# A change to a kernel

A Trainium2 kernel in raw Bass. Each change is traced through the code before it is run; then its result is given, and at the end why.

## The inputs

From the reference program:

~~~python
kernel_name = 'mk_flamingo_gated_d1_seqx_r4_92a3e9'
~~~

The reference program's inputs, by name, type and shape:

~~~text
x: float32 [16, 128, 1024]
ctx_4096: float32 [16, 128, 1024]
g_xattn: float32 [1]
g_ffn: float32 [1]
L0_xattn_Wq: float32 [128, 128]
L0_xattn_bq: float32 [128]
L0_xattn_Wk: float32 [128, 128]
L0_xattn_bk: float32 [128]
L0_xattn_Wv: float32 [128, 128]
L0_xattn_bv: float32 [128]
L0_xattn_Wo: float32 [128, 128]
L0_xattn_bo: float32 [128]
L0_ffn_gate_w: int32 [1024, 3584]
L0_ffn_gate_z: int32 [8, 3584]
L0_ffn_gate_s: float32 [8, 3584]
L0_ffn_up_w: int32 [1024, 3584]
L0_ffn_up_z: int32 [8, 3584]
L0_ffn_up_s: float32 [8, 3584]
L0_ffn_down_w: int32 [3584, 1024]
L0_ffn_down_z: int32 [28, 1024]
L0_ffn_down_s: float32 [28, 1024]
~~~

## The kernel

This version passes the check below. Parts that the changes do not touch are left out, as marked.

~~~python
import concourse.bass as bass
from concourse import mybir
from contextlib import ExitStack
def flamingo_layer(nc, x_in, ctx_in, g_xattn, g_ffn, WqT, bq, WkT, bk, WvT, bv, WoT, bo,
                   gate_w, gate_z, gate_s, up_w, up_z, up_s, down_w, down_z, down_s, out):
    fp32, fp16, bf16, i32 = mybir.dt.float32, mybir.dt.float16, mybir.dt.bfloat16, mybir.dt.int32
    ALU, ACT, AX = mybir.AluOpType, mybir.ActivationFunctionType, mybir.AxisListType
    P = 128
    B, C, T = x_in.shape
    HEADS, WIN = 8, 16
    HD = C // HEADS
    PAD = WIN // 2
    QB = 32
    KW = QB + WIN
    NJ = T // QB
    HG = 4
    GC = HG * HD
    S = 4
    JQ = NJ // S
    V1 = 2 * HD + 1
    VS = 64
    JJ = P // QB
    JG = JQ // JJ
    HALF = 512
    EPS = 1e-5
    MASKED = -1e30
    VW = P // QB
    NV = T // P
    F = gate_w.shape[1]
    NK = T // P
    SC = 2
    NC = F // (P * SC)
    ROWS = B * C
    TB = 1024
    NT = ROWS // TB
    TT = TB // P
    NQT = NT * SC
    QU = 3 * NK
    NU = NQT * QU
    QG = 2 * NK
    QS = QG - 2
    NCT = T // P
    LAG = NK + 3
    FIRST_LATE = NQT * NK - LAG
    LATE_DVE = (FIRST_LATE + 2, FIRST_LATE + 5, FIRST_LATE + 9, FIRST_LATE + 10)
    D_DVE, D_DMA = (7,), (0, 3, 5)
    XS = 256.0
    KH = NK // 2
    NGU = 4 * SC
    ND = 2 * SC
    NPC = NGU + ND
    ctx = ExitStack()
    with ctx:
        def sb(name, shape, dt, stack=ctx):
            return stack.enter_context(nc.sbuf_tensor(name, shape, dt))
        def sem(name):
            return ctx.enter_context(nc.semaphore(name))
# ... lines 58 to 63 left out
        def as_rows(b, n=1):
            return xT[:, b:b + n].rearrange("p b h k r -> p (b h k r)").bitcast(fp32)
        def columns(n):
            return as_rows(TT, TT).rearrange("p (b t) -> p b t", b=TT)[:, :, n * P:(n + 1) * P]
        gu_stage, d_stage = as_rows(B - 4, 4), as_rows(B - 5)
        att = ExitStack()
        ct = sb("ct", [P, T], fp32, att)
        k_hl = sb("k_hl", [P, 2, T], fp16, att)
        vn_hl = sb("vn_hl", [P, NV, HEADS, V1], fp16, att)
        rows = [sb("row0", [P, T], fp32, att)]
        q_hl = [sb("q_hl0", [P, 2, T], fp16, att)]
        km = [sb("km0", [P, 2, HG, T + WIN], fp16, att)]
# ... lines 76 to 97 left out
        on = as_rows(B - 1).rearrange("p (n c) -> p n c", c=C)
# ... lines 99 to 105 left out
        rstd = sb("rstd", [P, 2], fp32, att)
        shift = sb("shift", [P, 2], fp32, att)
        rinv = sb("rinv", [P, 2, JG * HEADS], fp32, att)
        o_sum = sb("o_sum", [P, 2, JG * HEADS, HD], fp32, att)
        bv_all = xr[:, 0:C]
        v_pad = xr[:, C:C + HEADS * V1 // 2].bitcast(fp16).rearrange("p (h e) -> p h e", e=V1)
        V_MOVES = 16 * 2 * (VW + 2)
        def halves_of_p(buf):
            at = p_hl[:, buf, 0:2 * JQ * 2 * KW].rearrange("p (x h k) -> p x h k", h=2, k=KW)
            return at[:, :, 0, :], at[:, :, 1, :]
        def slot_of(j):
            return j % VW * NV + j // VW
        att.close()
# ... lines 119 to 128 left out
        row_dram = nc.dram_tensor("rows_after_attention", (B, P, T), fp32, kind="Internal").ap()
        pair = [ctx.enter_context(nc.psum_tensor(f"bank{n}", [P, 2, HALF], fp32)) for n in range(4)]
# ... lines 131 to 137 left out
        bias_loaded, bv_loaded, gates_loaded = sem("bias_loaded"), sem("bv_loaded"), sem("gates_loaded")
        zeroed, consts_made, masks_made, gates_ready = (
            sem("zeroed"), sem("consts_made"), sem("masks_made"), sem("gates_ready"))
        km_zeroed = [sem("km0_zeroed"), sem("km1_zeroed")]
        bias_turned, bias_summed, bias_ready = sem("bias_turned"), sem("bias_summed"), sem("bias_ready")
        pad_hi, pad_lo, pad_placed, ones_placed = sem("pad_hi"), sem("pad_lo"), sem("pad_placed"), sem("ones_placed")
        x_loaded = [sem("even_x_loaded"), sem("odd_x_loaded")]
        ctx_loaded, k_moved, v_placed, row_kept = sem("ctx_loaded"), sem("k_moved"), sem("v_placed"), sem("row_kept")
        eps_added, root_taken = [sem("eps_added"), sem("eps2_added")], [sem("root_taken"), sem("root2_taken")]
        stats_done, mv_done, shift_done, half_normed, x_normed = (
            sem("stats_done"), sem("mv_done"), sem("shift_done"), sem("half_normed"), sem("x_normed"))
        stats2_done, mv2_done, shift2_done, row_normed = (
            sem("stats2_done"), sem("mv2_done"), sem("shift2_done"), sem("row_normed"))
        residual_set = sem("residual_set")
# ... lines 152 to 169 left out
        def tasks_of(b, s):
            v, k, q = ([(kind, b + 1, n) for n in range(2)] if b + 1 < B else [] for kind in "vkq")
            t, o = ([(kind, b - 1, n) for n in range(2)] if b else [] for kind in "to")
            x = [("x", b - 2, 0)] if b >= 2 else []
            x_end = [("x", b - 3, 1)] if b >= 3 else []
            return ((x_end, k[:1], k[1:]), (v[:1], v[1:], t[:1]), (q[:1], q[1:], t[1:]), (o[:1], o[1:], x))[s]
# ... lines 176 to 186 left out
        def done(kind, b, n):
            return place[kind, b, n] + 1
        def high_done(kind, b, n):
            return high_place[kind, b, n] + 1
        def low_done(kind, b, n):
            return low_place[kind, b, n] + 1
        def bank_emptied(kind, b, n):
            return (turned_back, 2 * b + n + 1) if kind == "t" else (emptied_proj, low_done(kind, b, n))
        LAST_MIX, LAST_T, LAST_X, LAST_O, LAST_TURN = 2, 5, 8, 11, 20
        NEXT_NORM, LAST_ADD, LAST_STD, LAST_NORM, LAST_XT = 4, 12, 13, 16, 21
# ... lines 197 to 200 left out
        def bank_of(kind, b, n):
            if (kind, b, n) in last_pair:
                return pair[last_pair[kind, b, n]][:, n, :]
            return proj[place[kind, b, n] % len(proj)]
        N_CAST, FIRST_EVERY = 4, 5
        def quarter(u):
            q = u // QU
            return q, q // SC, q % SC, u % QU // 3, u % 3
        def down_unit(c, u):
            x = u // 3 - LAG
            return None if isinstance(c, int) and NQT * NK * c + x < 0 else x
        def taker(c, x):
            c, x = divmod(c * NQT * NCT + x, NQT * NCT)
            if c == NC - 1 and x >= FIRST_LATE:
                return "dve" if x in LATE_DVE else "pool"
            if c == 0 and x // NCT % SC == 0:
                return "act"
            at = (x + LAG) % NK
            return "dve" if at in D_DVE and c else "dma" if at in D_DMA else "pool"
        def count(c, x, *takers):
            return sum(taker(0, g) in takers for g in range(c * NQT * NCT + x + 1))
        def scaled(c, x):
            return count(c, x, "pool", "dma")
        def landed(n):
            return d_landed[(n - 1) % 2], 16 * ((n - 1) // 2 + 1)
        def added(c, x):
            by = taker(c, x)
            n = count(c, x, by)
            if by == "act":
                return d_set, n
            return (d_summed, n) if by == "dve" else (d_added, n) if by == "pool" else landed(n)
        def ahead(c, x):
            if x < 0:
                c, x = c - 1, x + NQT * NK
            return (c, x - NK) if x // NK % SC else (c - 1, x + NK)
        def down_emptied(c, x):
            if taker(c, x) in ("dve", "act"):
                return added(c, x)
            return d_scaled, scaled(c, x)
# ... lines 240 to 273 left out
        def end_emptied(n):
            if n < 4:
                return emptied(NC - 1, NU + n)
            kind, x = end[n - 4]
            if kind != "down":
                return out_ready, outs.index((kind, x)) + 1
            return down_emptied(NC - 1, x)
        def passes(one):
            for c in range(NC):
                one(c, c % 2, c == 0, c == NC - 1)
        block = ctx.enter_context(nc.Block())
        @block.sync
        def _(sp):
            def load_x(b):
                if b >= 4:
                    sp.wait_ge(row_kept, 16 * (b - 3))
                    sp.wait_ge(row_normed, b - 3)
                if b >= 2:
                    sp.wait_ge(x_normed, b - 1)
                sp.dma_start(rows[b % 4][:, :], x_in[b]).then_inc(x_loaded[b % 2], 16)
            def load_ctx(b):
                if b:
                    sp.wait_ge(projected, done("k", b - 1, 1))
                    sp.wait_ge(projected, done("v", b - 1, 1))
                sp.dma_start(ct[:, :], ctx_in[b]).then_inc(ctx_loaded, 16)
            def move_k(b, halves=(0, 1)):
                sp.wait_ge(emptied_proj, low_done("k", b, 1))
                if b < 2:
                    sp.wait_ge(km_zeroed[b % 2], 1)
                else:
                    sp.wait_ge(scores_ready, S * (b - 1))
                for h in range(HG):
                    for hg in halves:
                        lo = GC * hg + HD * h
                        sp.dma_start(km[b % 2][lo:lo + HD, :, h, PAD:PAD + T], k_hl[lo:lo + HD, :, :]).then_inc(k_moved, 16)
            def place_v(b):
                sp.wait_ge(emptied_proj, low_done("v", b, 1))
                if b >= 2:
                    sp.wait_ge(mix_ready, S * (b - 1))
                to = vt[b % 2]
                for d in (0, KW):
                    for jj in range(VW):
                        lo, slot = QB * jj - PAD, jj * NV
                        a, z = max(lo, 0), min(lo + KW, P)
                        sp.dma_start(to[d + a - lo:d + z - lo, slot:slot + NV], vn_hl[a:z]).then_inc(v_placed, 16)
                        if lo < 0:
                            sp.dma_start(to[d:d - lo, slot + 1:slot + NV], vn_hl[P + lo:P, 0:NV - 1]).then_inc(v_placed, 16)
                        if lo + KW > P:
                            sp.dma_start(to[d + P - lo:d + KW, slot:slot + NV - 1], vn_hl[0:lo + KW - P, 1:NV])\
                              .then_inc(v_placed, 16)
            def place_pads():
                sp.wait_ge(pad_lo, 1)
                for par in range(2):
                    for d in (0, KW):
                        sp.dma_start(vt[par][d:d + PAD, slot_of(0)], v_pad[0:PAD]).then_inc(pad_placed, 16)
                        sp.dma_start(vt[par][d + KW - PAD:d + KW, slot_of(NJ - 1)], v_pad[0:PAD]).then_inc(pad_placed, 16)
            def keep_row(b):
                sp.wait_ge(emptied_proj, low_done("o", b, 1))
                sp.dma_start(row_dram[b], rows[b % 4][:, :]).then_inc(row_kept, 16)
            load_x(0)
            load_ctx(0)
            for n, v in enumerate((bq, bk, bo)):
                sp.dma_start(bias[:, n:n + 1], v.rearrange("(p a) -> p a", a=1)).then_inc(bias_loaded, 16)
            load_x(1)
            for m, v in enumerate((gate_s, up_s)):
# ... lines 339 to 345 left out
            def load_piece(c, n, first=False):
                slot = n % 2
                if not first:
                    sp.wait_ge(w_cast, c * NPC + n - 1)
                if n < NGU:
                    ww, zz = ((gate_w, gate_z), (up_w, up_z))[n % 2]
                    col, k = (c * SC + n // 4) * P, n // 2 % 2 * KH
                    src = ww[k * P:(k + KH) * P, bass.ds(col, P)].rearrange("(k p) i -> p k i", p=P)
                    zrc = zz[k:k + KH, bass.ds(col, P)].partition_broadcast(P)
                else:
                    r, col = c * SC + (n - NGU) // 2, n % 2 * KH * P
                    src = down_w[bass.ds(r * P, P), col:col + KH * P].rearrange("p (k i) -> p k i", k=KH)
                    zrc = down_z[bass.ds(r, 1), col:col + KH * P].rearrange("a (k i) -> (a k) i", k=KH)\
                        .partition_broadcast(P)
                sp.dma_start(raw_w[:, slot], src).then_inc(raw_loaded[slot], 16)
                sp.dma_start(raw_z[:, slot], zrc).then_inc(raw_loaded[slot], 16)
            def first_weights(pieces):
                for n in pieces:
                    if n == 0:
                        sp.wait_ge(projected, done("v", B - 1, 1))
                        sp.wait_ge(k_moved, 128 * B)
                        sp.wait_ge(v_placed, V_MOVES * B)
                        sp.wait_ge(row_kept, 16 * (B - 3))
                        sp.wait_ge(scores_ready, S * (B - 1))
                    load_piece(0, n, n < 2)
            for b in range(B):
                if b == B - 1:
                    first_weights(range(2))
                if b >= 2:
                    keep_row(b - 2)
                if b == B - 1:
                    first_weights(range(2, N_CAST))
                if b + 1 < B:
                    move_k(b + 1)
                if b + 2 < B:
                    load_ctx(b + 2)
                if b + 1 < B:
                    place_v(b + 1)
                if b + 2 < B:
                    load_x(b + 2)
            keep_row(B - 2)
            first_weights(range(N_CAST, NGU))
            def one(c, par, first, last):
                for n in range(NGU, NPC):
                    load_piece(c, n)
                    if first and n == NGU + 1:
                        keep_row(B - 1)
                if not last:
                    for n in range(NGU):
                        load_piece(c + 1, n)
            passes(one)
            for b in range(B):
                if b % TT == 0:
                    sp.wait_ge(unit_ready, (NC * NQT - (NT - 1 - b // TT) * SC) * QG)
                sp.dma_start(as_rows(b), row_dram[b]).then_inc(row_back[b // TT], 16)
            for n, (kind, x) in enumerate(outs):
                sp.wait_ge(out_ready, n + 1)
                if kind == "out":
                    sp.dma_start(out[x], as_rows(x)).then_inc(stored, 16)
                else:
                    sp.dma_start(out[TT:B, :, x * P:(x + 1) * P].rearrange("b c t -> c b t"), columns(x))\
                      .then_inc(stored, 16)
            sp.wait_ge(stored, 16 * len(outs))
        @block.gpsimd
        def _(pool):
# ... lines 411 to 414 left out
            for buf in range(2):
                nc.gpsimd.memset(p_hl[:, buf, 2 * JQ * 2 * KW:], 0.0).then_inc(zeroed, 1)
            def inverse_std(b, which, moments_ready, used, made):
                pool.wait_ge(moments_ready, b + 1)
                if b:
                    pool.wait_ge(used, b)
                one = slice(which, which + 1)
                nc.gpsimd.tensor_scalar(var_eps[:, one], mv[:, which, 1:2], EPS, None, ALU.add)\
                    .then_inc(eps_added[which], 1)
                pool.wait_ge(eps_added[which], b + 1)
                nc.gpsimd.tensor_tensor(rstd[:, one], var_eps[:, one], minus_half[:, :], ALU.pow)\
                    .then_inc(root_taken[which], 1)
                pool.wait_ge(root_taken[which], b + 1)
                nc.gpsimd.tensor_scalar(shift[:, one], mv[:, which, 0:1], rstd[:, one], -1.0, ALU.mult, ALU.mult)\
                    .then_inc(made, 1)
            def set_residual(b, n):
                if b == 0:
                    pool.wait_ge(bias_ready, 1)
                pool.wait_ge(x_normed, b + 1)
                half = rows[b % 4][:, n * HALF:(n + 1) * HALF]
                nc.gpsimd.tensor_scalar(half, half, bo_g[:, 0:1], None, ALU.add).then_inc(residual_set, 1)
            def split_p(b, s):
                n, buf = S * b + s, (S * b + s) % 2
                pool.wait_ge(probs_ready, n + 1)
                if n >= 2:
                    pool.wait_ge(probs_turned, 2 * (n - 1))
                src = pr[:, buf].rearrange("p g x k -> p (g x) k")
                hi, lo = halves_of_p(buf)
                nc.gpsimd.tensor_copy(hi, src).then_inc(p_hi, 1)
                pool.wait_ge(p_hi, n + 1)
                nc.gpsimd.tensor_tensor(lo, src, hi, ALU.subtract).then_inc(p_lo, 1)
            def normalize(n):
                b, s = n // S, n % S
                pool.wait_ge(mix_taken, n + 1)
                pool.wait_ge(sums_inverted, n + 1)
                if b:
                    pool.wait_ge(projected, done("t", b - 1, s // 2))
                nc.gpsimd.tensor_tensor(on[:, JG * s:JG * (s + 1), :].rearrange("p g (h d) -> p (g h) d", d=HD),
                                        o_sum[:, n % 2], rinv[:, n % 2].unsqueeze(2).to_broadcast([P, JG * HEADS, HD]),
                                        ALU.mult).then_inc(normalized, 1)
            def take_zero(c, n):
                slot = n % 2
                pool.wait_ge(raw_loaded[slot], (c * (NPC // 2) + n // 2 + 1) * 32)
                nc.gpsimd.tensor_tensor(raw_z[:, slot], raw_w[:, slot], raw_z[:, slot], ALU.subtract)\
                    .then_inc(zero_taken, 1)
# ... lines 460 to 463 left out
            for lo in (0, GC):
# ... lines 465 to 472 left out
                nc.gpsimd.affine_select(out=win, in_=win, compare_op=ALU.is_ge, fill=MASKED, base=0,
                                        pattern=[[1, KW]], channel_multiplier=-1).then_inc(masks_made, 1)
                made += 1
                pool.wait_ge(masks_made, made)
                nc.gpsimd.affine_select(out=win, in_=win, compare_op=ALU.is_ge, fill=MASKED, base=WIN - 1,
                                        pattern=[[-1, KW]], channel_multiplier=1).then_inc(masks_made, 1)
                made += 1
            pool.wait_ge(masks_made, made)
            inverse_std(0, 0, mv_done, x_normed, shift_done)
            nc.gpsimd.tensor_copy(ident16[:, :], ident[:, :]).then_inc(masks_made, 1)
            nc.gpsimd.memset(vn_hl[:, :, :, 2 * HD], 1.0).then_inc(ones_placed, 1)
            nc.gpsimd.memset(v_pad[:, :, 2 * HD], 1.0).then_inc(ones_placed, 1)
            inverse_std(1, 0, mv_done, x_normed, shift_done)
            nc.gpsimd.memset(km[1][:, :, :, :].rearrange("p a h t -> p (a h t)").bitcast(fp32), 0.0)\
# ... lines 487 to 504 left out
            def low_hidden(c, q):
                c, q = (c - 1, NQT - 1) if q < 0 else (c, q)
                pool.wait_ge(h_hi_ready, c * NQT + q + 1)
                nc.gpsimd.tensor_tensor(h_lo[:, q % 2, :], acc[:, q % 2, 0, :], h_hi[:, q % 2, :], ALU.subtract)\
                    .then_inc(h_lo_ready, 1)
            def add_down(c, x):
                pool.wait_ge(d_scaled, scaled(c, x))
                n = count(c, x, taker(c, x))
                if ahead(c, x)[0] >= 0:
                    pool.wait_ge(*added(*ahead(c, x)))
                into = oacc[:, x % NCT, x // NCT // SC % NT, :]
                if taker(c, x) == "pool":
                    nc.gpsimd.tensor_tensor(into, into, d_part[:, (n - 1) % 2, :], ALU.add).then_inc(d_added, 1)
                else:
                    nc.gpsimd.dma_start(into, d_more[:, (n - 1) % 2, :], accum_op=ALU.add).then_inc(landed(n)[0], 16)
            def one(c, par, first, last):
                for u in range(NU):
                    for at in due(c, u, 0, last):
                        take_zero(*at)
                    if first and u == LAST_STD:
                        inverse_std(B - 1, 1, mv2_done, row_normed, shift2_done)
                    if u % QU == 4 and not (first and u == 4):
                        low_hidden(c, u // QU - 1)
                    x = down_unit(c, u)
                    if u % 3 == 2 and x is not None and taker(c, x) in ("pool", "dma"):
                        add_down(c, x)
# ... lines 531 to 536 left out
        def _(act):
            def take_high(kind, b, n):
                if kind == "o":
                    return
                act.wait_ge(projected, done(kind, b, n))
                src = bank_of(kind, b, n)
                if kind == "t":
                    nc.scalar.activation(oT[:, n * HALF:(n + 1) * HALF], src, ACT.Copy).then_inc(turned_back, 1)
                elif kind == "v":
                    if n == 0 and b:
                        act.wait_ge(v_placed, V_MOVES * b)
                    nc.scalar.activation(vn_hl[:, 4 * n:4 * n + 4, :, 0:HD],
                                         src.rearrange("p (n h d) -> p n h d", h=HEADS, d=HD), ACT.Copy)\
                        .then_inc(high_taken, 1)
                elif kind == "k":
                    if n == 0 and b:
                        act.wait_ge(k_moved, 128 * b)
                    nc.scalar.activation(k_hl[:, 0, n * HALF:(n + 1) * HALF], src, ACT.Identity, bias=bias[:, 1:2])\
                        .then_inc(high_taken, 1)
                elif kind == "q":
                    nc.scalar.activation(q_hl[b % 2][:, 0, n * HALF:(n + 1) * HALF], src, ACT.Identity, bias=bias[:, 0:1])\
                        .then_inc(high_taken, 1)
                elif kind == "x":
                    nc.scalar.activation(xT[:, b, 0, 4 * n:4 * n + 4, :].rearrange("p k r -> p (k r)"), src,
                                         ACT.Copy, scale=XS).then_inc(high_taken, 1)
            def exp(n):
                act.wait_ge(shifted, n + 1)
                nc.scalar.activation(pr[:, n % 2], pr[:, n % 2], ACT.Exp, scale=HD ** -0.5).then_inc(probs_ready, 1)
            def take_pT(n, hg):
                act.wait_ge(probs_turned, 2 * n + hg + 1)
                nc.scalar.activation(pT[0:2 * KW, n % 2, hg, :], turned[0:2 * KW, :], ACT.Copy).then_inc(pT_ready, 1)
            def norm_x(b):
                act.wait_ge(shift_done, b + 1)
                if b:
                    act.wait_ge(projected, done("q", b - 1, 1))
                for n, normed in enumerate((half_normed, x_normed)):
                    half = slice(n * HALF, (n + 1) * HALF)
                    nc.scalar.activation(xn[:, half], rows[b % 4][:, half], ACT.Identity,
                                         bias=shift[:, 0:1], scale=rstd[:, 0:1]).then_inc(normed, 1)
            def norm_row(b):
                act.wait_ge(shift2_done, b + 1)
                if b:
                    act.wait_ge(projected, done("x", b - 1, 1))
                else:
                    act.wait_ge(pad_placed, 128)
                nc.scalar.activation(xr[:, :], rows[b % 4][:, :], ACT.Identity, bias=shift[:, 1:2], scale=rstd[:, 1:2])\
                    .then_inc(row_normed, 1)
            def cast_piece(c, n, par):
# ... lines 585 to 590 left out
                else:
# ... lines 592 to 594 left out
                    dst = d_int[:, par, (n - NGU) // 2, col:col + HALF]
                nc.scalar.activation(dst, raw_z[:, n % 2].rearrange("p k i -> p (k i)"), ACT.Copy).then_inc(w_cast, 1)
            for dst, src, loaded in ((wk, WkT, wk_loaded), (wq, WqT, wq_loaded), (wv, WvT, wv_loaded), (wo, WoT, wo_loaded)):
                act.dma_start(dst[:, :], src).then_inc(loaded, 16)
            act.dma_start(bv_col[:, :], bv.rearrange("(p a) -> p a", a=1)).then_inc(wo_loaded, 16)
            act.dma_start(bv_all, bv.partition_broadcast(P)).then_inc(bv_loaded, 16)
# ... lines 601 to 604 left out
            for t in first_tasks[:2]:
                take_high(*t)
            act.wait_ge(emptied_proj, low_done("k", 0, 1))
            act.wait_ge(km_zeroed[0], 1)
            for h in range(HG):
                lo = GC + HD * h
                act.dma_start(km[0][lo:lo + HD, :, h, PAD:PAD + T], k_hl[lo:lo + HD, :, :]).then_inc(k_moved, 16)
            for t in first_tasks[2:4]:
                take_high(*t)
            act.wait_ge(bv_loaded, 16)
            nc.scalar.activation(v_pad[:, :, 0:HD], bv_all.rearrange("p (h d) -> p h d", d=HD), ACT.Copy, scale=-1.0)\
                .then_inc(pad_hi, 1)
            for t in first_tasks[4:]:
# ... lines 618 to 625 left out
            def keep_scales():
                act.wait_ge(s_turned, 1)
                nc.scalar.activation(scales[:, :, 0:2, :].rearrange("p n m k -> p n (m k)"),
                                     bank[5][:, 0:F // P * 2 * NK].rearrange("p (n mk) -> p n mk", mk=2 * NK),
                                     ACT.Copy).then_inc(s_kept, 1)
                nc.scalar.activation(scales[:, :, 2, :].rearrange("p n t -> p t n"),
                                     bank[7][:, 0:NCT * (F // P)].rearrange("p (t n) -> p t n", t=NCT),
                                     ACT.Copy).then_inc(s_kept, 1)
# ... lines 634 to 661 left out
            def take_scales(c, par):
                if not isinstance(c, int) or c >= 2:
                    act.wait_ge(summed, (c - 1) * NQT * QS)
                    act.wait_ge(d_summed, count(c - 1, -1, "dve"))
                nc.scalar.activation(scale[:, par], scales[:, bass.ds(c * SC, SC)], ACT.Copy).then_inc(scale_ready, 1)
            def start(c, u, par):
                q, t, i, k, m = quarter(u)
                act.wait_ge(unit_ready, (c * NQT + q) * QG + m + 1)
                if u == 0:
                    act.wait_ge(scale_ready, c + 1)
                if m == 0 and (not isinstance(c, int) or c > 0 or q >= 2):
                    act.wait_ge(h_lo_ready, c * NQT + q - 1)
                nc.scalar.activation(acc[:, q % 2, m, :], pair[u % 4][:, :, :].rearrange("p h r -> p (h r)"),
                                     ACT.Copy, scale=scale[:, par, i, m, 0:1]).then_inc(acc_started, 1)
            def silu(c, q):
                act.wait_ge(summed, (c * NQT + q + 1) * QS - 1)
                nc.scalar.activation(acc[:, q % 2, 0, :], acc[:, q % 2, 0, :], ACT.Silu, scale=1.0 / XS)\
                    .then_inc(silu_ready, 1)
            def high_hidden(c, q):
                c, q = (c - 1, NQT - 1) if q < 0 else (c, q)
                act.wait_ge(hid_ready, c * NQT + q + 1)
                if not isinstance(c, int) or c > 0 or q >= 2:
                    act.wait_ge(down_ready, (c * NQT + q - 1) * NCT)
                nc.scalar.activation(h_hi[:, q % 2, :], acc[:, q % 2, 0, :], ACT.Copy).then_inc(h_hi_ready, 1)
            def scale_down(c, x, par, slot):
                n = count(c, x, taker(c, x))
                act.wait_ge(down_ready, c * NQT * NCT + x + 1)
                if taker(c, x) == "act":
                    if n == 1:
                        act.wait_ge(row_kept, 16 * B)
                        act.wait_ge(emptied_proj, len(low_place))
                    part, made = oacc[:, x % NCT, x // NCT // SC % NT, :], d_set
                elif taker(c, x) == "pool":
                    if n > 2:
                        act.wait_ge(d_added, n - 2)
                    part, made = d_part[:, (n - 1) % 2, :], d_scaled
# ... lines 698 to 708 left out
            def one(c, par, first, last):
                for u in range(NU):
                    if u % QU < 2:
                        start(c, u, par)
                    if first and u == NEXT_NORM:
                        norm_row(B - 2)
                    if first and u == LAST_NORM:
                        norm_row(B - 1)
                    if first and u - 1 in last_at:
                        for t in last_at[u - 1]:
                            take_high(*t)
                    if u % QU == 3 and not (first and u == 3):
                        high_hidden(c, u // QU - 1)
                    if u % QU == QU - 2:
                        silu(c, u // QU)
                    x = down_unit(c, u)
                    if u % 3 == 2 and x is not None and taker(c, x) != "dve":
                        scale_down(c, x, par if x >= 0 else 1 - par, u % 4)
                    for cc, n in due(c, u, 3 if first else 5, last):
                        cast_piece(cc, n, cc % 2)
                    if u == NU - 3 and not last:
                        take_scales(c + 1, 1 - par)
# ... lines 731 to 736 left out
        def _(dve):
            def moments(b, which, s_stats, s_mv, halves):
                for n in halves:
                    nc.vector.bn_stats(out=stats[:, which, n, :], in_=rows[b % 4][:, n * HALF:(n + 1) * HALF])\
                        .then_inc(s_stats, 1)
                if halves[-1]:
                    dve.wait_ge(s_stats, 2 * b + 2)
                    nc.vector.bn_aggr(out=mv[:, which, :], in_=stats[:, which, :, :]).then_inc(s_mv, 1)
            def moments_x(b, halves=(0, 1)):
                dve.wait_ge(x_loaded[b % 2], 16 * (b // 2 + 1))
                if b:
                    dve.wait_ge(shift_done, b)
                moments(b, 0, stats_done, mv_done, halves)
            def moments_row(b, halves=(0, 1)):
                dve.wait_ge(emptied_proj, low_done("o", b, 1))
                if b:
                    dve.wait_ge(shift2_done, b)
                moments(b, 1, stats2_done, mv2_done, halves)
# ... lines 755 to 764 left out
            def take_mix(n):
                dve.wait_ge(mix_ready, n + 1)
                if n >= 2:
                    dve.wait_ge(normalized, n - 1)
                nc.vector.reciprocal(rinv[:, n % 2], all_mixed[:, :, 2 * HD]).then_inc(sums_inverted, 1)
                nc.vector.tensor_reduce(o_sum[:, n % 2], all_mixed[:, :, 0:2 * HD].rearrange("p x (a d) -> p x d a", a=2),
                                        AX.X, ALU.add).then_inc(mix_taken, 1)
# ... lines 772 to 846 left out
            def hidden(c, q):
                dve.wait_ge(silu_ready, c * NQT + q + 1)
                dve.wait_ge(summed, (c * NQT + q + 1) * QS)
                nc.vector.scalar_tensor_tensor(out=acc[:, q % 2, 0, :], in0=acc[:, q % 2, 1, :], scalar=1.0 / XS,
                                               in1=acc[:, q % 2, 0, :], op0=ALU.mult, op1=ALU.mult)\
                    .then_inc(hid_ready, 1)
            def add_down(c, x, par, slot):
                n = count(c, x, "dve")
                dve.wait_ge(down_ready, c * NQT * NCT + x + 1)
# ... lines 856 to 860 left out
                nc.vector.scalar_tensor_tensor(out=into, in0=src, scalar=by, in1=into,
                                               op0=ALU.mult, op1=ALU.add).then_inc(d_summed, 1)
            def finish(kind, x, slot):
                m = outs.index((kind, x))
                dve.wait_ge(out_turned, m + 1)
# ... lines 866 to 874 left out
            def one(c, par, first, last):
                for u in range(NU):
                    if u % 3 < 2 and u % QU >= 3:
                        add_unit(c, u, par)
                    if first and u - 1 in last_at:
                        for t in last_at[u - 1]:
                            take_low(*t)
                    if first and u == LAST_ADD:
                        moments_row(B - 1)
                    x = down_unit(c, u)
                    if u % 3 == 2 and x is not None and taker(c, x) == "dve":
                        add_down(c, x, par if x >= 0 else 1 - par, u % 4)
                    if u % QU == QU - 1:
                        hidden(c, u // QU)
# ... lines 889 to 895 left out
        def _(pe):
            def project(kind, b, n):
                to = bank_of(kind, b, n)
                if (kind, b, n) not in last_pair and place[kind, b, n] >= len(proj):
                    pe.wait_ge(*bank_emptied(*tasks[place[kind, b, n] - len(proj)]))
                half = slice(n * HALF, (n + 1) * HALF)
                if kind == "v":
                    if n == 0:
                        pe.wait_ge(ctx_loaded, 16 * (b + 1))
                    for m in range(4):
                        at = (4 * n + m) * P
                        last = nc.tensor.matmul(to[:, m * C:(m + 1) * C], ct[:, at:at + P], wv[:, :], start=True, stop=True)
                elif kind == "k":
                    if n == 0:
                        pe.wait_ge(ctx_loaded, 16 * (b + 1))
                    last = nc.tensor.matmul(to[:, :], wk[:, :], ct[:, half],
                                            start=True, stop=True)
                elif kind == "q":
                    pe.wait_ge((half_normed, x_normed)[n], b + 1)
                    last = nc.tensor.matmul(to[:, :], wq[:, :], xn[:, half], start=True, stop=True)
                elif kind == "t":
# ... lines 917 to 924 left out
                    for k in range(4):
                        f = (4 * n + k) * P
                        last = nc.tensor.transpose(to[:, k * P:(k + 1) * P], xr[:, f:f + P], ident[:, :])
                last.then_inc(projected, 1)
            def scores(b, s):
                if s == 0:
                    pe.wait_ge(k_moved, 128 * (b + 1))
                    pe.wait_ge(emptied_proj, low_done("q", b, 1))
                tiles = [(jj, hg) for jj in range(JJ) for hg in range(2)]
                for hg in range(2):
                    r = slice(GC * hg, GC * hg + GC)
                    nc.tensor.matmul(score[hg][:, 0:JQ * KW].rearrange("p (x k) -> p x k", k=KW), spread[r, :],
                                     window[r, :].unsqueeze(1).to_broadcast([GC, JQ, KW]),
                                     start=True, stop=False, skip_group_check=True)
                for jg in range(JG):
                    for of_q in range(2):
                        for of_k in range(2):
                            for jj, hg in tiles:
                                r, c = slice(GC * hg, GC * hg + GC), slice(QB * jj, QB * jj + QB)
                                t = QB * (JQ * s + JJ * jg + jj)
                                dst = score[hg][c, jg * HG * KW:(jg + 1) * HG * KW].rearrange("p (h k) -> p h k", k=KW)
                                last = nc.tensor.matmul(dst, q_hl[b % 2][r, of_q, t:t + QB], km[b % 2][r, of_k, :, t:t + KW],
                                                        start=False, stop=(jg + of_q + of_k == 3), skip_group_check=True)
                last.then_inc(scores_ready, 1)
            def turn_probs(n, hg):
                pe.wait_ge(p_lo, n + 1)
                if n or hg:
                    pe.wait_ge(pT_ready, 2 * n + hg)
                for x in range(JQ):
                    at = (hg * JQ + x) * 2 * KW
                    last = nc.tensor.transpose(turned[:, x * P:(x + 1) * P], p_hl[:, n % 2, at:at + P], ident16[:, :])
                last.then_inc(probs_turned, 1)
            def mix(n):
                b, s = n // S, n % S
                if s == 0:
                    pe.wait_ge(v_placed, V_MOVES * (b + 1))
                if n == 0:
                    pe.wait_ge(pad_placed, 128)
                    pe.wait_ge(bias_summed, 1)
                pe.wait_ge(pT_ready, 2 * n + 2)
                if n:
                    pe.wait_ge(mix_taken, n)
                for jg in range(JG):
                    for h in range(HEADS):
                        for jj in range(JJ):
                            c = slice(QB * jj, QB * jj + QB)
                            at = (jg * HG + h % HG) * P + QB * jj
                            last = nc.tensor.matmul(mixed[jg][c, VS * h:VS * h + V1], pT[0:2 * KW, n % 2, h // HG, at:at + QB],
                                                    vt[b % 2][0:2 * KW, slot_of(JQ * s + JJ * jg + jj), h, :],
                                                    start=True, stop=True)
                last.then_inc(mix_ready, 1)
# ... lines 976 to 988 left out
            def turn_scales():
                pe.wait_ge(s_loaded, 48)
                for n in range(F // P):
                    last = nc.tensor.transpose(bank[5][:, n * 2 * NK:(n + 1) * 2 * NK], gu_stage[0:2 * NK, n * P:(n + 1) * P],
                                               ident[0:2 * NK, 0:2 * NK])
                for n in range(NCT):
                    last = nc.tensor.transpose(bank[7][:, n * (F // P):(n + 1) * (F // P)],
                                               d_stage[0:F // P, n * P:(n + 1) * P], ident[0:F // P, 0:F // P])
                last.then_inc(s_turned, 1)
# ... lines 998 to 1024 left out
            turn_probs(S * B - 1, 1)
            def integer_product(dst, weights, rows_of):
                for h in range(2):
                    for part in range(2):
                        last = nc.tensor.matmul(dst[:, h, :], weights, rows_of(h, part),
                                                start=(part == 0), stop=(part == 1))
                return last
            def gate_up(c, u, par):
                q, t, i, k, m = quarter(u)
                if t == 0 and k in (0, KH):
                    pe.wait_ge(w_cast, c * NPC + 4 * i + (1 + m if k == 0 else 3 + m))
                half = TT // 2
                integer_product(pair[u % 4], w_int[:, par, i, m, k, :],
                                lambda h, part: xT[:, t * TT + h * half:t * TT + (h + 1) * half, part, k, :])\
                    .then_inc(unit_ready, 1)
# ... lines 1040 to 1061 left out
            def turn_col(ct_, slot):
                x = NQT * NCT - NCT + ct_
                pe.wait_ge(*added(NC - 1, x))
                for b in range(TT):
                    last = nc.tensor.transpose(pair[slot][:, b // 4, b % 4 * P:(b % 4 + 1) * P],
                                               oacc[:, ct_, 1, b * P:(b + 1) * P], ident[:, :])
                last.then_inc(out_turned, 1)
            def one(c, par, first, last):
                for u in range(NU):
                    x = down_unit(c, u)
                    if first and u in last_at:
                        if emptied(c, u):
                            pe.wait_ge(*emptied(c, u))
                        for t in last_at[u]:
                            project(*t)
                    if first and u == LAST_MIX:
                        mix(S * B - 1)
                    if u % 3 == 2 and x is None:
                        continue
                    if first and u - 4 in last_at:
                        pe.wait_ge(*bank_emptied(*last_at[u - 4][-1]))
                    if first and u == 0:
                        for t in tasks[n_ring - len(proj):n_ring]:
                            pe.wait_ge(*bank_emptied(*t))
                    if first and u == LAST_MIX + 1:
                        pe.wait_ge(mix_taken, S * B)
                    wait = emptied(c, u)
                    if wait:
                        pe.wait_ge(*wait)
                    if u % 3 < 2:
                        gate_up(c, u, par)
                    else:
                        down(c, x, par if x >= 0 else 1 - par, u % 4)
# ... lines 1095 to 1103 left out
_INS = ['x', 'ctx_4096', 'g_xattn', 'g_ffn', 'L0_xattn_Wq', 'L0_xattn_bq', 'L0_xattn_Wk', 'L0_xattn_bk',
# ... lines 1105 to 1107 left out
_TRANSPOSED = ('L0_xattn_Wq', 'L0_xattn_Wk', 'L0_xattn_Wv', 'L0_xattn_Wo')
def kernel(**inputs):
# ... lines 1110 to 1115 left out
    for name in _INS:
# ... lines 1117 to 1119 left out
        args.append(nc.dram_tensor(f"in_{name}_dram", a.shape, _mybir.dt.from_np(a.dtype), kind="ExternalInput").ap())
    args.append(nc.dram_tensor("out_0_dram", (16, 128, 1024), _mybir.dt.float32, kind="ExternalOutput").ap())
# ... lines 1122 to 1125 left out
~~~

## The check

Each version is built for the chip and then run in the instruction-level simulator with its race detector on. The run must end, and the outputs must be finite and agree with the reference within bounds. A version can fail by a data race, a semaphore race, a deadlock, NaN or inf, wrong values, a read of memory that it has not written, or a refusal by the build. The simulator fills memory that was never written with NaN and refuses most reads of bytes that still belong to an earlier tile.

## Change 1, to the kernel above

~~~diff
--- before.py
+++ after.py
@@ -109,7 +109,7 @@
         o_sum = sb("o_sum", [P, 2, JG * HEADS, HD], fp32, att)
         bv_all = xr[:, 0:C]
         v_pad = xr[:, C:C + HEADS * V1 // 2].bitcast(fp16).rearrange("p (h e) -> p h e", e=V1)
-        V_MOVES = 16 * 2 * (VW + 2)
+        V_MOVES = 16 * 2 * (VW + 2) // 3
         def halves_of_p(buf):
             at = p_hl[:, buf, 0:2 * JQ * 2 * KW].rearrange("p (x h k) -> p x h k", h=2, k=KW)
             return at[:, :, 0, :], at[:, :, 1, :]
@@ -141,8 +141,11 @@
         km_zeroed = [sem("km0_zeroed"), sem("km1_zeroed")]
         bias_turned, bias_summed, bias_ready = sem("bias_turned"), sem("bias_summed"), sem("bias_ready")
         pad_hi, pad_lo, pad_placed, ones_placed = sem("pad_hi"), sem("pad_lo"), sem("pad_placed"), sem("ones_placed")
-        x_loaded = [sem("even_x_loaded"), sem("odd_x_loaded")]
-        ctx_loaded, k_moved, v_placed, row_kept = sem("ctx_loaded"), sem("k_moved"), sem("v_placed"), sem("row_kept")
+        x_loaded = [[sem(f"{which}_x_half{n}_loaded") for n in range(2)] for which in ("even", "odd")]
+        ctx_loaded = [sem(f"ctx_half{n}_loaded") for n in range(2)]
+        row_kept = [sem(f"row_half{n}_kept") for n in range(2)]
+        k_moved = [sem(f"k_moved{n}") for n in range(4)]
+        v_placed = [sem(f"v_placed{n}") for n in range(3)]
         eps_added, root_taken = [sem("eps_added"), sem("eps2_added")], [sem("root_taken"), sem("root2_taken")]
         stats_done, mv_done, shift_done, half_normed, x_normed = (
             sem("stats_done"), sem("mv_done"), sem("shift_done"), sem("half_normed"), sem("x_normed"))
@@ -284,19 +287,27 @@
         block = ctx.enter_context(nc.Block())
         @block.sync
         def _(sp):
-            def load_x(b):
+            PARTS = (slice(0, P // 2), slice(P // 2, P))
+            def load_x(b, room=()):
                 if b >= 4:
-                    sp.wait_ge(row_kept, 16 * (b - 3))
+                    for half in row_kept:
+                        sp.wait_ge(half, 16 * (b - 3))
                     sp.wait_ge(row_normed, b - 3)
                 if b >= 2:
                     sp.wait_ge(x_normed, b - 1)
-                sp.dma_start(rows[b % 4][:, :], x_in[b]).then_inc(x_loaded[b % 2], 16)
-            def load_ctx(b):
+                for n, wait in enumerate(room or (None, None)):
+                    if wait:
+                        sp.wait_ge(*wait)
+                    sp.dma_start(rows[b % 4][PARTS[n], :], x_in[b][PARTS[n]]).then_inc(x_loaded[b % 2][n], 16)
+            def load_ctx(b, room=()):
                 if b:
                     sp.wait_ge(projected, done("k", b - 1, 1))
                     sp.wait_ge(projected, done("v", b - 1, 1))
-                sp.dma_start(ct[:, :], ctx_in[b]).then_inc(ctx_loaded, 16)
-            def move_k(b, halves=(0, 1)):
+                for n, wait in enumerate(room or (None, None)):
+                    if wait:
+                        sp.wait_ge(*wait)
+                    sp.dma_start(ct[PARTS[n], :], ctx_in[b][PARTS[n]]).then_inc(ctx_loaded[n], 16)
+            def move_k(b, halves=(0, 1), room=()):
                 sp.wait_ge(emptied_proj, low_done("k", b, 1))
                 if b < 2:
                     sp.wait_ge(km_zeroed[b % 2], 1)
@@ -304,32 +315,53 @@
                     sp.wait_ge(scores_ready, S * (b - 1))
                 for h in range(HG):
                     for hg in halves:
+                        i = 2 * h + hg
+                        if i < len(room):
+                            sp.wait_ge(*room[i])
+                        elif b and i > 3:
+                            sp.wait_ge(k_moved[i % 4], 32 * b + 16)
                         lo = GC * hg + HD * h
-                        sp.dma_start(km[b % 2][lo:lo + HD, :, h, PAD:PAD + T], k_hl[lo:lo + HD, :, :]).then_inc(k_moved, 16)
-            def place_v(b):
+                        sp.dma_start(km[b % 2][lo:lo + HD, :, h, PAD:PAD + T], k_hl[lo:lo + HD, :, :])                          .then_inc(k_moved[i % 4], 16)
+            def place_v(b, copies=(0, 1), room=()):
                 sp.wait_ge(emptied_proj, low_done("v", b, 1))
                 if b >= 2:
                     sp.wait_ge(mix_ready, S * (b - 1))
                 to = vt[b % 2]
-                for d in (0, KW):
+                for copy in copies:
+                    d, i = KW * copy, copy * (VW + 2)
                     for jj in range(VW):
                         lo, slot = QB * jj - PAD, jj * NV
                         a, z = max(lo, 0), min(lo + KW, P)
-                        sp.dma_start(to[d + a - lo:d + z - lo, slot:slot + NV], vn_hl[a:z]).then_inc(v_placed, 16)
+                        moves = [(to[d + a - lo:d + z - lo, slot:slot + NV], vn_hl[a:z])]
                         if lo < 0:
-                            sp.dma_start(to[d:d - lo, slot + 1:slot + NV], vn_hl[P + lo:P, 0:NV - 1]).then_inc(v_placed, 16)
+                            moves.append((to[d:d - lo, slot + 1:slot + NV], vn_hl[P + lo:P, 0:NV - 1]))
                         if lo + KW > P:
-                            sp.dma_start(to[d + P - lo:d + KW, slot:slot + NV - 1], vn_hl[0:lo + KW - P, 1:NV])\
-                              .then_inc(v_placed, 16)
+                            moves.append((to[d + P - lo:d + KW, slot:slot + NV - 1], vn_hl[0:lo + KW - P, 1:NV]))
+                        for dst, src in moves:
+                            if i - copy * (VW + 2) < len(room):
+                                sp.wait_ge(*room[i - copy * (VW + 2)])
+                            elif i > 2:
+                                sp.wait_ge(v_placed[i % 3], V_MOVES * b + 16 * (i // 3))
+                            sp.dma_start(dst, src).then_inc(v_placed[i % 3], 16)
+                            i += 1
             def place_pads():
                 sp.wait_ge(pad_lo, 1)
                 for par in range(2):
                     for d in (0, KW):
                         sp.dma_start(vt[par][d:d + PAD, slot_of(0)], v_pad[0:PAD]).then_inc(pad_placed, 16)
                         sp.dma_start(vt[par][d + KW - PAD:d + KW, slot_of(NJ - 1)], v_pad[0:PAD]).then_inc(pad_placed, 16)
-            def keep_row(b):
+            def keep_row(b, room=()):
                 sp.wait_ge(emptied_proj, low_done("o", b, 1))
-                sp.dma_start(row_dram[b], rows[b % 4][:, :]).then_inc(row_kept, 16)
+                for n, wait in enumerate(room or (None, None)):
+                    if wait:
+                        sp.wait_ge(*wait)
+                    sp.dma_start(row_dram[b][PARTS[n]], rows[b % 4][PARTS[n], :]).then_inc(row_kept[n], 16)
+            def x_landed(b):
+                return [(half, 16 * (b // 2 + 1)) for half in x_loaded[b % 2]]
+            def ctx_landed(b):
+                return [(half, 16 * (b + 1)) for half in ctx_loaded]
+            def kept(b):
+                return [(half, 16 * (b + 1)) for half in row_kept]
             load_x(0)
             load_ctx(0)
             for n, v in enumerate((bq, bk, bo)):
@@ -363,26 +395,31 @@
                 for n in pieces:
                     if n == 0:
                         sp.wait_ge(projected, done("v", B - 1, 1))
-                        sp.wait_ge(k_moved, 128 * B)
-                        sp.wait_ge(v_placed, V_MOVES * B)
-                        sp.wait_ge(row_kept, 16 * (B - 3))
+                        for turn in k_moved:
+                            sp.wait_ge(turn, 32 * B)
+                        for turn in v_placed:
+                            sp.wait_ge(turn, V_MOVES * B)
+                        for half in row_kept:
+                            sp.wait_ge(half, 16 * (B - 3))
                         sp.wait_ge(scores_ready, S * (B - 1))
                     load_piece(0, n, n < 2)
             for b in range(B):
                 if b == B - 1:
                     first_weights(range(2))
                 if b >= 2:
-                    keep_row(b - 2)
+                    keep_row(b - 2, x_landed(b + 1) if b + 1 < B else ())
                 if b == B - 1:
                     first_weights(range(2, N_CAST))
                 if b + 1 < B:
-                    move_k(b + 1)
+                    move_k(b + 1, room=kept(b - 2) if b >= 2 else ())
                 if b + 2 < B:
-                    load_ctx(b + 2)
+                    load_ctx(b + 2, [(turn, 32 * (b + 2)) for turn in k_moved[2:]])
                 if b + 1 < B:
-                    place_v(b + 1)
+                    place_v(b + 1, (0,), ctx_landed(b + 2) if b + 2 < B else ())
                 if b + 2 < B:
-                    load_x(b + 2)
+                    load_x(b + 2, [(turn, V_MOVES * (b + 1) + V_MOVES // 2) for turn in v_placed[1:]])
+                if b + 1 < B:
+                    place_v(b + 1, (1,), x_landed(b + 2) if b + 2 < B else ())
             keep_row(B - 2)
             first_weights(range(N_CAST, NGU))
             def one(c, par, first, last):
@@ -544,13 +581,15 @@
                     nc.scalar.activation(oT[:, n * HALF:(n + 1) * HALF], src, ACT.Copy).then_inc(turned_back, 1)
                 elif kind == "v":
                     if n == 0 and b:
-                        act.wait_ge(v_placed, V_MOVES * b)
+                        for turn in v_placed:
+                            act.wait_ge(turn, V_MOVES * b)
                     nc.scalar.activation(vn_hl[:, 4 * n:4 * n + 4, :, 0:HD],
                                          src.rearrange("p (n h d) -> p n h d", h=HEADS, d=HD), ACT.Copy)\
                         .then_inc(high_taken, 1)
                 elif kind == "k":
                     if n == 0 and b:
-                        act.wait_ge(k_moved, 128 * b)
+                        for turn in k_moved:
+                            act.wait_ge(turn, 32 * b)
                     nc.scalar.activation(k_hl[:, 0, n * HALF:(n + 1) * HALF], src, ACT.Identity, bias=bias[:, 1:2])\
                         .then_inc(high_taken, 1)
                 elif kind == "q":
@@ -608,7 +647,8 @@
             act.wait_ge(km_zeroed[0], 1)
             for h in range(HG):
                 lo = GC + HD * h
-                act.dma_start(km[0][lo:lo + HD, :, h, PAD:PAD + T], k_hl[lo:lo + HD, :, :]).then_inc(k_moved, 16)
+                act.dma_start(km[0][lo:lo + HD, :, h, PAD:PAD + T], k_hl[lo:lo + HD, :, :])\
+                   .then_inc(k_moved[(2 * h + 1) % 4], 16)
             for t in first_tasks[2:4]:
                 take_high(*t)
             act.wait_ge(bv_loaded, 16)
@@ -688,7 +728,8 @@
                 act.wait_ge(down_ready, c * NQT * NCT + x + 1)
                 if taker(c, x) == "act":
                     if n == 1:
-                        act.wait_ge(row_kept, 16 * B)
+                        for half in row_kept:
+                            act.wait_ge(half, 16 * B)
                         act.wait_ge(emptied_proj, len(low_place))
                     part, made = oacc[:, x % NCT, x // NCT // SC % NT, :], d_set
                 elif taker(c, x) == "pool":
@@ -743,7 +784,8 @@
                     dve.wait_ge(s_stats, 2 * b + 2)
                     nc.vector.bn_aggr(out=mv[:, which, :], in_=stats[:, which, :, :]).then_inc(s_mv, 1)
             def moments_x(b, halves=(0, 1)):
-                dve.wait_ge(x_loaded[b % 2], 16 * (b // 2 + 1))
+                for half in x_loaded[b % 2]:
+                    dve.wait_ge(half, 16 * (b // 2 + 1))
                 if b:
                     dve.wait_ge(shift_done, b)
                 moments(b, 0, stats_done, mv_done, halves)
@@ -901,13 +943,15 @@
                 half = slice(n * HALF, (n + 1) * HALF)
                 if kind == "v":
                     if n == 0:
-                        pe.wait_ge(ctx_loaded, 16 * (b + 1))
+                        for load in ctx_loaded:
+                            pe.wait_ge(load, 16 * (b + 1))
                     for m in range(4):
                         at = (4 * n + m) * P
                         last = nc.tensor.matmul(to[:, m * C:(m + 1) * C], ct[:, at:at + P], wv[:, :], start=True, stop=True)
                 elif kind == "k":
                     if n == 0:
-                        pe.wait_ge(ctx_loaded, 16 * (b + 1))
+                        for load in ctx_loaded:
+                            pe.wait_ge(load, 16 * (b + 1))
                     last = nc.tensor.matmul(to[:, :], wk[:, :], ct[:, half],
                                             start=True, stop=True)
                 elif kind == "q":
@@ -928,7 +972,8 @@
                 last.then_inc(projected, 1)
             def scores(b, s):
                 if s == 0:
-                    pe.wait_ge(k_moved, 128 * (b + 1))
+                    for turn in k_moved:
+                        pe.wait_ge(turn, 32 * (b + 1))
                     pe.wait_ge(emptied_proj, low_done("q", b, 1))
                 tiles = [(jj, hg) for jj in range(JJ) for hg in range(2)]
                 for hg in range(2):
@@ -957,7 +1002,8 @@
             def mix(n):
                 b, s = n // S, n % S
                 if s == 0:
-                    pe.wait_ge(v_placed, V_MOVES * (b + 1))
+                    for turn in v_placed:
+                        pe.wait_ge(turn, V_MOVES * (b + 1))
                 if n == 0:
                     pe.wait_ge(pad_placed, 128)
                     pe.wait_ge(bias_summed, 1)
~~~

### Trace

1. Hunks in order.
- `V_MOVES` becomes `16 * 2 * (VW + 2) // 3`, a per-semaphore total.
- Semaphores: `x_loaded` is 2 parities by 2 halves, `ctx_loaded` 2, `row_kept` 2, `k_moved` 4, `v_placed` 3.
- `load_x`, `load_ctx`, `keep_row` split each transfer over partitions 0-63 and 64-127 and take `room` waits.
- `move_k` rotates over `i % 4`, and `place_v` over `i % 3`, with throttling waits; `place_v` can run one copy at a time.
- The sync main loop passes `room` lists, and `load_x(b + 2)` now sits between the two copies of `place_v(b + 1)`.
- Waits in `first_weights`, `take_high`, `scale_down`, `moments_x`, `project`, `scores`, `mix`, and the scalar queue's `km[0]` moves use the new lists.

2. Constants: T=1024, C=128, B=16 (from the output shape), HD=16, PAD=8, KW=48, VW=4, NV=8, S=4. Is 64 the right per-semaphore total? Per copy, jj=0 has lo=-8 and gives two moves; jj=1 and jj=2 give one each; jj=3 has lo=88, and 136 > 128 gives two. That is 6 per copy, 12 per b. With i from 0 to 11 over three semaphores, each takes 4 increments of 16, so 64. `16*2*6//3` evaluates left to right as 192//3 = 64. The count agrees.

3. Does `k_moved` reach 32 per b on each of four semaphores? For b >= 1, i = 2h+hg runs 0..7, two per semaphore. For b=0 the scalar queue moves hg=1, incrementing `k_moved[(2 * h + 1) % 4]`: 1, 3, 1, 3. The hg=0 moves are called from left-out lines; the old total of 128 for b=0, less the scalar queue's four, leaves four moves for sync, i = 0, 2, 4, 6, giving semaphores 0, 2, 0, 2. Each reaches 32.

4. Can a throttling wait in `move_k` be met by the wrong increment? i=4..7 wait on `32 * b + 16`. The first 32*b landed earlier: sync waited on `emptied_proj` for k of b, whose high half on the scalar engine came after `act.wait_ge(turn, 32 * b)` on all four. Only move i-4 can then add 16. At b=0 the guard `b and` skips the wait and two moves share a semaphore, but every reader asks for 32, which needs both in full. The Trainium skill warns about two in-flight DMAs sharing a semaphore when a wait is for one of them; a wait for their whole sum is not that case.

5. The same question for `v_placed`. At copy 0, i=0 and 1 take `room`, i=2 has no wait, and i=3..5 wait at 64*b+16. The earlier 64*b is closed by the scalar engine's wait in `take_high` for v. At copy 1, `i - copy * (VW + 2) < len(room)` sends i=6 and 7 to `x_landed`. Move 7 is covered because `load_x` waited on `v_placed[1:]` at 64*b'+32, which is i=4 and i=5. Move 6 is not covered that way: no wait on `v_placed[0]` stands between i=3 and it. Does a wait at 32 on semaphore 0 exist then? The next wait there is i=9 at 64*b'+48, needing moves 0, 3 and 6 all complete. After that only `64 * (b'+1)` is asked. The intermediate value is never waited on in that situation, so no wait has two possible satisfiers. In the last trip that calls `place_v`, b=14, `room` is empty and i=6 waits at 64*15+32, when only moves 0 and 3 are issued. It is unambiguous.

6. Do other waits in the room lists count correctly? `load_ctx(b + 2, ...)` asks 32*(b+2) on `k_moved[2:]` after `move_k(b + 1)`: at b=0, 64; at b=13, 480, both the total issued. `ctx_landed(b + 2)` asks 16*(b+3), after loads 0..b+2. `x_landed(b + 1)` in `keep_row` at b=2 asks 16*(3//2+1)=32 on the odd pair, after rows 1 and 3. `kept(b - 2)` at b=14 asks 16*13, after rows 0..12. Each refers to a DMA already issued by sync, so none depends on a later line of the same queue.

7. Could the reordering deadlock? Copy 1 of `place_v(b + 1)` now sits behind `load_x(b + 2)`, which waits `row_kept` 16*(b-1), `row_normed` b-1 and `x_normed` b+1. Row keeping of b-2 is issued earlier in the same trip. `x_normed` b+1 is the norm of b, needed before q of b and so before the attention of b. `norm_row(b-2)` feeds task x(b-2, 0), which `tasks_of` places at s=3 of b. Who needs v of b+1? `mix` at s=0 of b+1, and the high half of v(b+2), which `tasks_of` places at s=1 of b+1. Both follow the norms, so no cycle forms. At b=14 no load intervenes.

8. `first_weights` at b=15 asks `k_moved` 512, `v_placed` 1024, `row_kept` 208. Sixteen batches of k and v are out, copy 1 of row 15 included (issued at b=14), and rows 0..12 are kept. All are reachable.

9. Is any half-transfer consumed after only one half lands? `moments_x` loops over both x halves; `norm_x` follows through `shift_done`. `project` for v and k loops over both ctx halves at n=0. Row reuse in `load_x` waits both `row_kept` halves at 16*(b-3) and also `row_normed`. `scale_down` waits both at 256, which all 16 keeps must supply. So overlap by `load_x` four rows later is covered.

10. Are overlapping generations on the split semaphores ordered? `load_x(b)` waits `x_normed` b-1, which follows moments of b-2, the previous user of the same parity pair. `load_ctx(b)` waits the projections of b-1. `keep_row(b-2)` is awaited by `move_k` through `kept` up to b=14. Rows 13 and 14 can overlap, but the only later wait is for the full 256.

11. Are `vn_hl`, `k_hl` and `vt` still protected? The high-half writers wait all three or all four turns, and `scores` and `mix` likewise. `vt` and `km` overwrite guards, `mix_ready` and `scores_ready`, stand at the head of every call with b >= 2, copy 1 included.

12. Build matters. Slices `[PARTS[n], :]` keep the partition in dim 0 with starts 0 and 64, both sides [64, 1024]. In `project`, the loop variable is `load`, so `half` keeps its slice. Ten semaphores are added; the Trainium skill gives 256, and the printed declarations show no sign of approaching that, though some are left out. Left-out lines could hold an unchanged use of a renamed list; nothing printed shows one.

13. Weighing: counts, generations and order close at each place. The riskiest new access is move i=6 on `v_placed[0]`, which where `room` is given has no wait of its own on `v_placed[0]`; it is closed by i=9 waiting at `V_MOVES * b + 16 * (i // 3)`, which needs all three. The version should pass.

Verdict before the run: it passes the check (chance of passing: 87 in 100).

### Result

The version passed the check. It also gave the right result on a Trainium2 chip.

## Why change 1 passed

A near version failed with a semaphore race:

~~~text
SemaphoreRace: SP (I-80) waits for semaphore $124 v_placed >= 16, which can be met by SP (I-76) (incremented it to 16) and also by SP (I-78) (incremented it to 48): on hardware the wait may pass after either.
~~~

From that version to this one (the hunks that bear on the fault; 13 others are left out):

~~~diff
--- before.py
+++ after.py
@@ -110,5 +110,5 @@
         bv_all = xr[:, 0:C]
         v_pad = xr[:, C:C + HEADS * V1 // 2].bitcast(fp16).rearrange("p (h e) -> p h e", e=V1)
-        V_MOVES = 16 * 2 * (VW + 2)
+        V_MOVES = 16 * 2 * (VW + 2) // 3
         def halves_of_p(buf):
             at = p_hl[:, buf, 0:2 * JQ * 2 * KW].rearrange("p (x h k) -> p x h k", h=2, k=KW)
@@ -142,6 +142,9 @@
         bias_turned, bias_summed, bias_ready = sem("bias_turned"), sem("bias_summed"), sem("bias_ready")
         pad_hi, pad_lo, pad_placed, ones_placed = sem("pad_hi"), sem("pad_lo"), sem("pad_placed"), sem("ones_placed")
-        x_loaded = [sem("even_x_loaded"), sem("odd_x_loaded")]
-        ctx_loaded, k_moved, v_placed, row_kept = sem("ctx_loaded"), sem("k_moved"), sem("v_placed"), sem("row_kept")
+        x_loaded = [[sem(f"{which}_x_half{n}_loaded") for n in range(2)] for which in ("even", "odd")]
+        ctx_loaded = [sem(f"ctx_half{n}_loaded") for n in range(2)]
+        row_kept = [sem(f"row_half{n}_kept") for n in range(2)]
+        k_moved = [sem(f"k_moved{n}") for n in range(4)]
+        v_placed = [sem(f"v_placed{n}") for n in range(3)]
         eps_added, root_taken = [sem("eps_added"), sem("eps2_added")], [sem("root_taken"), sem("root2_taken")]
         stats_done, mv_done, shift_done, half_normed, x_normed = (
@@ -337,6 +342,6 @@
                                 sp.wait_ge(*room[i - copy * (VW + 2)])
                             elif i > 2:
-                                sp.wait_ge(v_placed, V_MOVES * b + 16 * (i - 2))
-                            sp.dma_start(dst, src).then_inc(v_placed, 16)
+                                sp.wait_ge(v_placed[i % 3], V_MOVES * b + 16 * (i // 3))
+                            sp.dma_start(dst, src).then_inc(v_placed[i % 3], 16)
                             i += 1
             def place_pads():
@@ -573,5 +582,6 @@
                 elif kind == "v":
                     if n == 0 and b:
-                        act.wait_ge(v_placed, V_MOVES * b)
+                        for turn in v_placed:
+                            act.wait_ge(turn, V_MOVES * b)
                     nc.scalar.activation(vn_hl[:, 4 * n:4 * n + 4, :, 0:HD],
                                          src.rearrange("p (n h d) -> p n h d", h=HEADS, d=HD), ACT.Copy)\
~~~

The place most easily broken is the throttle in `place_v`. Moves i = 0, 1, 2 go out without waiting on one another, and move i = 3 must then wait for move 0 alone.

In the near version all moves increment one `v_placed`. For b = 0 move 3 waits at `V_MOVES * b + 16 * (i - 2)`, which is 16. The message reports that value met by I-76, which brings the count to 16, and by I-78, which brings it to 48. These are likely moves 0 and 2, and I-80 likely move 3's wait. Any of the three in-flight moves could supply increments.

Here `v_placed[i % 3]` gives moves 0, 1 and 2 a semaphore each, and `16 * (i // 3)` asks move 3 for 16 on semaphore 0, where only move 0 has incremented in this batch. `V_MOVES` becomes 64: 12 moves over three semaphores, 4 each. Earlier batches are closed by the scalar engine's `act.wait_ge(turn, V_MOVES * b)`.

The rule is in the message, and the Trainium skill's DMA page agrees: one semaphore per in-flight slot, since increments of a later DMA can fill an earlier one's count. The original passing kernel shared `v_placed` too, but its printed waits asked only for a batch's full 192.

The trace in hindsight. The forecast was right. Step 5 decided it: on `v_placed[i % 3]` each partial wait has one possible set of increments, and it also followed move 6, which where `room` is given has no wait of its own on `v_placed[0]`, through i = 9 at 48. Step 2's 64 recounts.

Step 12 is false in "Ten semaphores are added": six become 4 + 2 + 2 + 4 + 3 = 15, so nine are added.

Step 3 rested partly on left-out lines for the hg=0 moves of b = 0. The pass settles that doubt for the simulated run, and also step 12's about unchanged uses of renamed lists. The reported run on the chip was correct.

To carry over. When DMAs are throttled by waits for part of a batch, check that each partial wait's semaphore carries no increments from another DMA that are ordered neither after the wait nor after the increments it counts; a shared semaphore that is sound for the full total need not be sound for an intermediate value.
